# A change to a kernel

A Trainium2 kernel in raw Bass for eight cores. Each change is traced through the code before it is run; then its result is given, and at the end why.

## The inputs

From the reference program:

~~~python
kernel_name = 'mk_adaln_d1_jaxref_1024_7e81a6'
def setup_inputs(seed: int = 0):
    np.random.seed(seed)
    _w = jnp.asarray
    def _L0_attn_setup():
        import jax, jax.numpy as jnp
        import numpy as np
        K_HEADS = 16
        key = jax.random.key(seed)
        k1, k2 = jax.random.split(key)
        z = jax.random.normal(k1, (2, 2048, 1024), dtype=jnp.float32)
        W_qkv = jax.random.normal(k2, (3072, 1024), dtype=jnp.float32) * (1.0 / np.sqrt(1024))
        return {'z': z, 'W_qkv': W_qkv}
    _L0_attn_in = _L0_attn_setup()
    def _L0_ffn_setup():
        import jax, jax.numpy as jnp
        import numpy as np
        HIDDEN = 1024
        INNER = 4096
        def _weight_quant(w):
            scale = 1.0 / jnp.clip(jnp.mean(jnp.abs(w)), 1e-05)
            wq = jnp.clip(jnp.round(w * scale), -1.0, 1.0) / scale
            return w + jax.lax.stop_gradient(wq - w)
        def _act_quant(x):
            scale = 127.0 / jnp.clip(jnp.max(jnp.abs(x), axis=-1, keepdims=True), 1e-05)
            xq = jnp.clip(jnp.round(x * scale), -128.0, 127.0) / scale
            return x + jax.lax.stop_gradient(xq - x)
        def _bitlinear(x, w):
            return jnp.einsum('bsi,oi->bso', _act_quant(x), _weight_quant(w))
        key = jax.random.key(seed)
        k0, k1, k2, k3 = jax.random.split(key, 4)
        x = jax.random.normal(k0, (4, 2048, HIDDEN), dtype=jnp.float32)
        w_gate = jax.random.normal(k1, (INNER, HIDDEN), dtype=jnp.float32) / np.sqrt(HIDDEN)
        w_up = jax.random.normal(k2, (INNER, HIDDEN), dtype=jnp.float32) / np.sqrt(HIDDEN)
        w_down = jax.random.normal(k3, (HIDDEN, INNER), dtype=jnp.float32) / np.sqrt(INNER)
        return {'x': x, 'w_gate': w_gate, 'w_up': w_up, 'w_down': w_down}
    _L0_ffn_in = _L0_ffn_setup()
    _L0_c = _w((lambda *s: np.random.randn(*s).astype(np.float32) * 0.05)(8, 1024))
    _L0_wmod = _w((lambda *s: np.random.randn(*s).astype(np.float32) * 0.05)(1024, 6 * 1024) * (1024 ** -0.5))
    _d = {
        "L0_attn_z": _L0_attn_in["z"],
        "L0_attn_W_qkv": _L0_attn_in["W_qkv"],
        "L0_ffn_w_gate": _L0_ffn_in["w_gate"],
        "L0_ffn_w_up": _L0_ffn_in["w_up"],
        "L0_ffn_w_down": _L0_ffn_in["w_down"],
        "L0_c": _L0_c,
        "L0_wmod": _L0_wmod,
    }
    _x0 = _d["L0_attn_z"]
    _d["L0_attn_z"] = jax.random.normal(jax.random.fold_in(jax.random.key(seed), 1), (8, 2048, 1024), dtype=_x0.dtype)
    del _x0
    return _d
~~~

## The kernel

This version passes the check below. Parts that the changes do not touch are left out, as marked.

~~~python
import numpy as np
import concourse.bass as bass
import concourse.mybir as mybir
from collections import deque
from concourse.bass_utils import run_bass_kernel_spmd
F32 = mybir.dt.float32
BF16 = mybir.dt.bfloat16
I32 = mybir.dt.int32
FP8 = mybir.dt.float8e4
AF = mybir.ActivationFunctionType
ALU = mybir.AluOpType
AX = mybir.AxisListType.X
D, T, NH, DH, NI = 1024, 2048, 16, 64, 4096
NP = NH // 2
NDB = D // 128
RND = 1.5 * 2.0 ** 23
EPS = 1e-5
ROOT = float(127 << 22)
TOP = 320.0
NPT = 8
class Lane:
    def __init__(self, nc, eng, name):
        self.e = eng
        self.sem = nc.alloc_semaphore("done_" + name)
        self.n = 0
        self.seen = {}
    def did(self, ins):
        ins.then_inc(self.sem, 1)
        self.n += 1
        return (self.sem, self.n)
    def need(self, *toks):
        for tok in toks:
            if tok is None:
                continue
            sem, val = tok
            if self.seen.get(id(sem), 0) < val:
                self.e.wait_ge(sem, val)
                self.seen[id(sem)] = val
class Flow:
    def __init__(self, nc, name):
        self.sem = nc.alloc_semaphore("dma_" + name)
        self.n = 0
    def go(self, lane, out, in_, **kw):
        lane.e.dma_start(out=out, in_=in_, **kw).then_inc(self.sem, 16)
        self.n += 16
        return (self.sem, self.n)
    def tok(self):
        return (self.sem, self.n) if self.n else None
def build_nc():
    nc = bass.Bass("TRN2", target_bir_lowering=False)
    PE, V = Lane(nc, nc.tensor, "pe"), Lane(nc, nc.vector, "dve")
    S, G = Lane(nc, nc.scalar, "act"), Lane(nc, nc.gpsimd, "pool")
    Y = Lane(nc, nc.sync, "sp")
    def din(name, shape, dt=F32):
        return nc.dram_tensor(name, shape, dt, kind="ExternalInput").ap()
    x_d = din("x", [T, D])
    xT_d = din("xT", [D, T])
    c_d = din("c", [1, D])
    wmod_d = din("wmodT", [6 * D, D])
    wqk_d = din("wqk", [NP * 128, 2048])
    wv_d = din("wv", [4 * 128, 2048])
    wg_d = din("wg", [128, 32768])
    wu_d = din("wu", [128, 32768])
    wd_d = din("wd", [128, 32768])
    identf_d = din("identf", [128, 128])
    onesf_d = din("onesf", [128, 128])
    onesb_d = din("onesb", [128, 128], BF16)
    bswap_d = din("bswap", [128, 128], BF16)
    cst_d = din("cst", [128, 4])
    x2_d = nc.dram_tensor("x2d", [4 * NP * 128, 512], F32, kind="Internal").ap()
    td_d = nc.dram_tensor("td", [128, 32768], FP8, kind="Internal").ap()
    out_d = nc.dram_tensor("outT", [D, T], F32, kind="ExternalOutput").ap()
    base = -(-nc.sbuf_base // 32) * 32
    KB = 1024
    def at(name, kb, shape, dt):
        return nc.alloc_sbuf_tensor_at(name, shape, dt, offset=base + int(kb * KB))[:]
# ... lines 77 to 112 left out
    PT = [at("PT%d" % i, o + 2 * i, [128, 1024], BF16) for i in range(NPT)]
# ... lines 114 to 116 left out
    o = 173
    stg = [at("stg%d" % i, o + 4 * i, [128, 1024], F32) for i in range(4)]
    o = 189
    Rt = at("Rt", o, [128, 512], F32)
    Dt = at("Dt", o + 2, [128, 1024], F32)
    xr = [at("xr%d" % i, o + 6 + 2 * i, [128, 512], F32) for i in range(2)]
    sqn = [at("sqn%d" % i, o + 10 + i, [128, 512], BF16) for i in range(2)]
    yrt = at("yrt", o + 12, [128, 512], F32)
    tdo = [at("tdo%d" % i, o + 14 + i, [128, 1024], FP8) for i in range(2)]
    Dc = at("Dc", o + 16, [128, 32], F32)
# ... lines 127 to 152 left out
    psS = nc.alloc_psum_tensor("psS", [128, 2048], F32)[:]
    psV = nc.alloc_psum_tensor("psV", [128, 1024], F32)[:]
    psA, psD = psV[:, 0:512], psV[:, 512:1024]
    psP = nc.alloc_psum_tensor("psP", [128, 1024], F32)[:]
    def bankS(i):
        return psS[:, i * 512:(i + 1) * 512]
    def bankP(i):
        return psP[:, i * 512:(i + 1) * 512]
    blk = nc.Block()
    blk.__enter__()
    f_c = Flow(nc, "const")
    for dst, src in [(cst, cst_d), (ident, identf_d), (onesf, onesf_d), (onesb, onesb_d),
                     (bswap, bswap_d)]:
        f_c.go(Y, dst, src)
    t_const = f_c.go(Y, cB, bass.AP(c_d.tensor, 0, [[0, 128], [1, D]]))
    for lane in (V, S, PE, G):
        lane.need(t_const)
    t_silc = S.did(S.e.activation(cB, cB, AF.Silu))
    f_wm = [Flow(nc, "wm%d" % i) for i in range(6)]
    wm_free = [None] * 6
    wm_tok = {}
    modt = {}
    def mod_load(k):
        b = k % 6
        Y.need(wm_free[b])
        wm_tok[k] = f_wm[b].go(Y, wm[b], wmod_d[k * 128:(k + 1) * 128, :])
    mj = {"t": None}
    def mod_dot(k):
        b = k % 6
        V.need(wm_tok[k], t_silc, mj["t"])
        t = V.did(V.e.scalar_tensor_tensor(mjunk, wm[b], 1.0, cB, ALU.mult, ALU.mult,
                                           accum_out=modv[:, k:k + 1]))
        mj["t"] = wm_free[b] = modt[k] = t
    def gate_vec(dst, col):
        src = modv[:, col:col + 8]
        tq, uq = gtmp[:, 0:8], gtmp[:, 8:16]
        V.need(modt[col + 7], gate_vec_t[0])
        a = V.did(V.e.tensor_scalar(tq, src, 0.25, None, ALU.max))
        b = V.did(V.e.tensor_scalar(uq, src, -0.25, None, ALU.min))
        c_ = V.did(V.e.tensor_scalar(dst, src, 0.0, None, ALU.is_ge))
        V.need(b)
        d_ = V.did(V.e.tensor_sub(tq, tq, uq))
        V.need(d_)
        e_ = V.did(V.e.tensor_mul(dst, dst, tq))
        V.need(e_)
        gate_vec_t[0] = V.did(V.e.tensor_add(dst, dst, uq))
        return gate_vec_t[0]
    gate_vec_t = [None]
    p_free = [None, None]
    p_next = [0]
    p_one = [False]
    def take_bank(b=None):
        if b is None:
            b = 1 if p_one[0] else p_next[0] % 2
            p_next[0] += 1
        PE.need(p_free[b])
        return b
    jobs = deque()
    job_state = {"cur": None, "due": 0.0}
    def job(n, needs, mm, after, cost):
        jobs.append((n, needs, mm, after))
        job_state["due"] += cost
    def run_jobs(budget):
        used = 0.0
        while used < budget:
            if job_state["cur"] is None:
                if not jobs:
                    return used
                n, needs, mm, after = jobs.popleft()
                needs()
                job_state["cur"] = [n, 0, mm, after, take_bank()]
            cur = job_state["cur"]
            ins, cost = cur[2](cur[1], bankP(cur[4]))
            cur[1] += 1
            used += cost
            job_state["due"] -= cost
            if cur[1] == cur[0]:
                tok = PE.did(ins)
                p_free[cur[4]] = cur[3](bankP(cur[4]), tok)
                job_state["cur"] = None
        return used
    f_wqk = [Flow(nc, "wqk%d" % i) for i in range(2)]
    f_wv = Flow(nc, "wv")
    wqk_tok, wv_tok = {}, {}
    wqk_free, wv_free = [None, None], [None]
    def load_wqk(c):
        G.need(wqk_free[c % 2])
        wqk_tok[c] = f_wqk[c % 2].go(G, wqk[c % 2], wqk_d[c * 128:(c + 1) * 128, :])
    def load_wv(p):
        G.need(wv_free[0])
        wv_tok[p] = f_wv.go(G, wv, wv_d[p * 128:(p + 1) * 128, :])
    exp_tok, s_tok, av_tok = {}, {}, {}
    k_tok, q_tok, v_tok = {}, {}, {}
    sq_free = [None, None]
    sq_n = [0]
    km_tok = {}
    def half(hd):
        return slice(64 * hd, 64 * hd + 64)
    def job_qk(c, w, n):
        wt = wqk[c % 2]
        if w:
            dst = [Kz[c % 2][h][half(h), n * 512:(n + 1) * 512] for h in range(2)]
            reader = s_tok.get((c - 2) * 64 + 63)
        else:
            dst = [Qz[(4 * c + n) % 3][h][half(h), :] for h in range(2)]
            reader = s_tok.get((4 * c + n - 3) * 16 + 15)
        sb = sq_n[0] % 2
        sq_n[0] += 1
        st = {}
        def needs():
            PE.need(wqk_tok[c])
        def mm(i, bank):
            return PE.e.matmul(bank, wt[:, (w * 8 + i) * 128:(w * 8 + i + 1) * 128],
                               hA[:, i * T + n * 512:i * T + (n + 1) * 512],
                               start=(i == 0), stop=(i == 7)), 1.0
        def after(bank, tok):
            wqk_free[c % 2] = tok
            S.need(tok, sq_free[sb])
            st["sq"] = S.did(S.e.activation(sqn[sb], bank, AF.Square))
            V.need(st["sq"], reader, ones_tok)
            V.did(V.e.tensor_copy(dst[0], bank[half(0), :]))
            t = V.did(V.e.tensor_copy(dst[1], bank[half(1), :]))
            if w:
                k_tok[(c, n)] = t
            return t
        job(8, needs, mm, after, 8.0)
        def needs_n():
            PE.need(st["sq"])
        def mm_n(i, bank):
            return PE.e.matmul(bank, bswap, sqn[sb], start=True, stop=True), 1.0
        def after_n(bank, tok):
            sq_free[sb] = tok
            V.need(tok)
            if w:
                t = V.did(V.e.reduce_max(nkm[:, n:n + 1], bank, axis=AX))
                if n == 3:
                    V.need(t)
                    a = V.did(V.e.reduce_max(nkm[:, 4:5], nkm[:, 0:4], axis=AX))
                    V.need(a)
                    a = V.did(V.e.tensor_scalar(nkm[:, 5:6].bitcast(I32),
                                                nkm[:, 4:5].bitcast(I32), 0.5, ROOT,
                                                ALU.mult, ALU.add))
                    V.need(a)
                    km_tok[c] = V.did(V.e.tensor_scalar(nkm[:, 6 + c % 2:7 + c % 2], nkm[:, 5:6],
                                                        -1.0, None, ALU.mult))
                return t
            t = V.did(V.e.tensor_scalar(yrt.bitcast(I32), bank.bitcast(I32), 0.5, ROOT,
                                        ALU.mult, ALU.add))
            V.need(t, km_tok[c])
            col = nkm[:, 6 + c % 2:7 + c % 2]
            qz = Qz[(4 * c + n) % 3]
            V.did(V.e.tensor_scalar(qz[0][64:65, :], yrt[64:65, :], col[64:65, :], TOP,
                                    ALU.mult, ALU.add))
            q_tok[(c, n)] = V.did(V.e.tensor_scalar(qz[1][0:1, :], yrt[0:1, :], col[0:1, :], TOP,
                                                    ALU.mult, ALU.add))
            return t
        return lambda: job(1, needs_n, mm_n, after_n, 1.0)
    def job_v(p, u):
        def needs():
            PE.need(wv_tok[p])
        def mm(i, bank):
            k, db = i // 8, i % 8
            kt = 2 * u + k
            return PE.e.matmul(bank[:, k * 256:(k + 1) * 256],
                               hA[:, db * T + kt * 128:db * T + (kt + 1) * 128],
                               wv[:, db * 256:(db + 1) * 256],
                               start=(db == 0), stop=(db == 7)), 0.5
        def after(bank, tok):
            wv_free[0] = tok
            for j in range(2):
                c = 2 * p + j
                V.need(tok, av_tok.get((c - 3) * 64 + 63), ones_tok)
                dst = Vt[c % 3][:, u * 512:(u + 1) * 512].rearrange(
                    "p (k h e) -> p k h e", k=2, h=2)[:, :, :, 0:64]
                src = bank.rearrange("p (k j h e) -> p k j h e", k=2, j=2, h=2)[:, :, j, :, :]
                t = V.did(V.e.tensor_copy(dst, src))
                v_tok[(c, u)] = t
            return t
        job(16, needs, mm, after, 8.0)
    for i in range(3):
        G.did(G.e.memset(Vt[i], 1.0))
    for i in range(3):
        for h in range(2):
            G.did(G.e.memset(Qz[i][h], 0.0))
    for i in range(2):
        for h in range(2):
            ones_tok = G.did(G.e.memset(Kz[i][h], 0.0))
            G.need(ones_tok)
            row = 64 * (1 - h)
            ones_tok = G.did(G.e.memset(Kz[i][h][row:row + 1, :], 1.0))
            G.need(ones_tok)
    load_wqk(0)
    load_wv(0)
    load_wqk(1)
    f_x = [Flow(nc, "x%d" % i) for i in range(8)]
    x_tok, x_free = {}, [None] * 8
    def x_load(t):
        Y.need(x_free[t % 8])
        x_tok[t] = f_x[t % 8].go(Y, xin[t % 8], x_d[t * 128:(t + 1) * 128, :])
    for k in range(6):
        mod_load(k)
    for t in range(4):
        x_load(t)
    bankS_free = [None] * 4
    bns_t = [None]
    stat_t, norm_t = {}, {}
    def stats(n):
# ... lines 360 to 373 left out
        bns_t[0] = stat_t[n] = V.did(V.e.scalar_tensor_tensor(
            rstd[:, 8:12], mu4, -1.0, rstd[:, 4:8], ALU.mult, ALU.mult))
    def normalize(n):
        S.need(stat_t[n])
        for i in range(4):
            xs = xin[(n * 4 + i) % 8]
            norm_t[n] = S.did(S.e.activation(xs, xs, AF.Identity, scale=rstd[:, 4 + i:5 + i],
                                             bias=rstd[:, 8 + i:9 + i]))
    def turn(n):
        PE.need(norm_t[n])
        last = [None, None]
        for db in range(8):
            b = db % 4
# ... lines 387 to 392 left out
            dst = hA[:, db * T + n * 512:db * T + (n + 1) * 512]
            if db % 2 or db == 4:
                S.need(tp, t_avec)
                bankS_free[b] = last[0] = S.did(S.e.activation(
                    dst, bankS(b), AF.Identity, scale=avec[:, db:db + 1], bias=modv[:, db:db + 1]))
            else:
                V.need(tp, t_avec)
                bankS_free[b] = last[1] = V.did(V.e.tensor_scalar(
                    dst, bankS(b), avec[:, db:db + 1], modv[:, db:db + 1], ALU.mult, ALU.add))
        for i in range(4):
            x_free[(n * 4 + i) % 8] = tp
# ... lines 404 to 406 left out
        if n == 1:
            for k in range(16, 22):
                mod_load(k)
        PE.need(last[0], last[1])
    def project(n):
        norm_k = job_qk(0, 1, n)
        job_v(0, 2 * n)
        norm_k()
        norm_q = job_qk(0, 0, 0) if n == 3 else None
        job_v(0, 2 * n + 1)
        if norm_q:
            norm_q()
        run_jobs(1e9)
# ... lines 420 to 424 left out
    stats(0)
    normalize(0)
    for k in range(12, 16):
        mod_dot(k - 6)
        mod_load(k)
    for k in range(10, 16):
        mod_dot(k)
    V.need(modt[15])
    t_avec = V.did(V.e.tensor_scalar(avec, modv[:, 8:16], 1.0, None, ALU.add))
    turn(0)
    for n in range(4):
        if n < 3:
            stats(n + 1)
            normalize(n + 1)
        project(n)
        if n < 3:
            turn(n + 1)
    f_st = [Flow(nc, "stg%d" % i) for i in range(4)]
    st_free = [None] * 4
    st_n = [0]
    tern_tok = {}
    mean_tok = [None, None, None]
    p1_last = [None]
    f_td = [Flow(nc, "tdo%d" % i) for i in range(2)]
    bg = deque()
    def piece_mean(m, k):
        src = (wg_d, wu_d, wd_d)[m]
        st = {}
        def load():
            b = st["b"] = st_n[0] % 4
            st_n[0] += 1
            Y.need(st_free[b])
            st["t"] = f_st[b].go(Y, stg[b], src[:, k * 1024:(k + 1) * 1024])
        def red():
            b = st["b"]
            V.need(st["t"])
            st_free[b] = mean_tok[m] = V.did(V.e.reduce_sum(
                macc[:, m * 32 + k:m * 32 + k + 1], stg[b], axis=AX, apply_absolute_value=True))
        return load, [red]
    def piece_tern(m, k):
        src = (wg_d, wu_d, wd_d)[m]
        st = {}
        def load():
            b = st["b"] = st_n[0] % 4
            st_n[0] += 1
            Y.need(st_free[b])
            st["t"] = f_st[b].go(Y, stg[b], src[:, k * 1024:(k + 1) * 1024])
        def p1():
            b = st["b"]
            G.need(st["t"], scale_tok[m])
            t = G.did(G.e.tensor_scalar(stg[b], stg[b], mstat[:, 4 * m + 1:4 * m + 2], RND,
                                        ALU.mult, ALU.add))
            G.need(t)
            st["p1"] = G.did(G.e.tensor_scalar(stg[b], stg[b], RND + 1.0, RND - 1.0,
                                               ALU.min, ALU.max))
        def p2():
            b = st["b"]
            if m < 2:
                dst = (tg, tu)[m][:, k * 1024:(k + 1) * 1024]
            else:
                dst = tdo[k % 2]
                V.need(f_td[k % 2].tok())
            V.need(st["p1"])
            if m == 0:
                V.need(x_free[7])
            t = V.did(V.e.tensor_scalar(dst, stg[b], -RND, None, ALU.add, saturate=False))
            st_free[b] = tern_tok[(m, k)] = t
            if m == 2:
                Y.need(t)
                f_td[k % 2].go(Y, td_d[:, k * 1024:(k + 1) * 1024], tdo[k % 2])
        return load, [p1, p2]
    scale_tok = [None, None, None]
    def job_scale(m):
        ms = mstat[:, 4 * m:4 * m + 4]
        def needs():
            V.need(mean_tok[m])
            t = V.did(V.e.reduce_sum(ms[:, 2:3], macc[:, m * 32:(m + 1) * 32], axis=AX))
            PE.need(t)
        def mm(i, bank):
            return PE.e.matmul(bank[:, 0:1], onesf, ms[:, 2:3], start=True, stop=True), 0.5
        def after(bank, tok):
            V.need(tok)
            t = V.did(V.e.tensor_scalar(ms[:, 0:1], bank[:, 0:1], 1.0 / (NI * D), 1e-5,
                                        ALU.mult, ALU.max))
            V.need(t)
            scale_tok[m] = V.did(V.e.reciprocal(ms[:, 1:2], ms[:, 0:1]))
            return t
        jobs.appendleft((1, needs, mm, after))
        job_state["due"] += 0.5
    def piece_mod(k):
        return (lambda: mod_load(k)), [lambda: mod_dot(k)]
    def vec_b():
        V.need(modt[39])
        vb_tok[0] = V.did(V.e.tensor_scalar(bvec, modv[:, 32:40], 1.0, None, ALU.add))
    vb_tok = [None]
    gv_tok = {}
    for m in range(2):
        for k in range(32):
            bg.append(piece_mean(m, k))
    bg.append((lambda: None, [lambda: job_scale(0)]))
    for k in range(24, 48):
        bg.append(piece_mod(k))
    bg.append((lambda: job_scale(1), [vec_b]))
    for m in range(2):
        for k in range(32):
            bg.append(piece_tern(m, k))
    for k in range(32):
        bg.append(piece_mean(2, k))
    bg.append((lambda: None, [lambda: job_scale(2)]))
    for k in range(32):
        bg.append(piece_tern(2, k))
    later = deque()
    def bg_tick(step, start=None):
        for _ in range(len(later)):
            when, part = later.popleft()
            if when <= step:
                part()
            else:
                later.append((when, part))
        if start and bg:
            load, parts = bg.popleft()
            load()
            for i, part in enumerate(parts):
                later.append((step + start + 3 * i, part))
    f_xr = [Flow(nc, "xr%d" % i) for i in range(2)]
    f_x2 = [Flow(nc, "x2s%d" % i) for i in range(2)]
    xr_tok = {}
    x2_tok = {}
    av_free = [None]
    den_free = [None]
    s_free = [None, None]
    def load_xr(g):
        c, q = g // 4, g % 4
        b = g % 2
        Y.need(f_x2[b].tok())
        xr_tok[g] = f_xr[b].go(Y, xr[b], xT_d[c * 128:(c + 1) * 128, q * 512:(q + 1) * 512])
    def emit_scores(s):
        g, kt = s // 16, s % 16
        c, q = g // 4, g % 4
        b = s % 2
        PE.need(s_free[b], k_tok[(c, kt // 4)], q_tok[(c, q)])
        for hd in range(2):
            ins = PE.e.matmul(bankS(2 * b + hd), Kz[c % 2][hd][:, kt * 128:(kt + 1) * 128],
                              Qz[g % 3][hd], start=True, stop=True)
        s_tok[s] = PE.did(ins)
    def emit_exp(s):
        b = s % 2
        S.need(s_tok[s], av_tok.get(s - NPT))
        exp_tok[s] = s_free[b] = S.did(S.e.activation(
            PT[s % NPT], psS[:, b * 1024:(b + 1) * 1024], AF.Exp, scale=0.125))
    def emit_av(s):
        g, kt = s // 16, s % 16
        c = g // 4
        if kt == 0:
            PE.need(av_free[0])
        PE.need(exp_tok[s], v_tok[(c, kt // 2)])
        for hd in range(2):
            vo = (kt * 2 + hd) * 128
            ins = PE.e.matmul((psA, psD)[hd], Vt[c % 3][:, vo:vo + 128],
                              PT[s % NPT][:, hd * 512:(hd + 1) * 512],
                              start=(kt == 0), stop=(kt == 15))
        av_tok[s] = PE.did(ins)
        if kt == 15:
            finish_group(g)
    rest = deque()
    def finish_group(g):
        lo, hi = slice(0, 64), slice(64, 128)
        V.need(av_tok[g * 16 + 15])
        t = V.did(V.e.transpose(Dt[hi, :], psV[hi, :]))
        V.need(t)
        t = V.did(V.e.reciprocal(Dc[hi, :], Dt[hi, :].rearrange("p (j i) -> p j i", i=32)[:, :, 0]))
        V.need(t)
        rest.append(lambda: divide(g, t))
    def divide(g, t):
        lo, hi = slice(0, 64), slice(64, 128)
        t = V.did(V.e.transpose(Dt[hi, :].rearrange("p (j i) -> p j i", i=32),
                                Dc[hi, :].unsqueeze(2).broadcast_to([64, 32, 32])))
        V.need(t)
        V.did(V.e.tensor_tensor(Rt[lo, :], psA[lo, :], Dt[hi, 0:512], ALU.mult))
        t = V.did(V.e.tensor_tensor(Rt[hi, :], psD[lo, :], Dt[hi, 512:1024], ALU.mult))
        av_free[0] = den_free[0] = t
        rest.append(lambda: add_residual(g, t))
    def add_residual(g, t):
        c, q = g // 4, g % 4
        b = g % 2
        V.need(t, xr_tok[g], gv_tok["a"])
        t = V.did(V.e.scalar_tensor_tensor(xr[b], Rt, gav[:, c:c + 1], xr[b], ALU.mult, ALU.add))
        Y.need(t)
        x2_tok[(c, q)] = f_x2[b].go(Y, x2_d[(q * NP + c) * 128:(q * NP + c + 1) * 128, :], xr[b])
        if g + 2 < 32:
            load_xr(g + 2)
    f_x2n = Flow(nc, "x2n")
    hq_tok, hq_free = {}, [None, None]
    al_tok = {}
    ln = {"x2n_free": None, "lb": [None, None], "lq": [None, None], "lam": None, "dg1": None}
    al_free = [None, None]
    def bc3(ap2, rep):
        return ap2.unsqueeze(1).broadcast_to([128, rep, ap2.shape[1]])
    def norm2_stages(g):
        q, off = g // 2, (g % 2) * 256
        st = {}
        x3 = x2n.rearrange("p (c t) -> p c t", c=8)
        def load():
            for c in range(NP):
                Y.need(x2_tok[(c, q)])
            Y.need(ln["x2n_free"], wqk_free[0], wqk_free[1])
            src = bass.AP(x2_d.tensor, q * NP * 128 * 512 + off,
                          [[512, 128], [128 * 512, NP], [1, 256]])
            st["x"] = f_x2n.go(Y, x3, src)
        def cast(j):
            def f():
                b = j % 2
                S.need(st["x"], ln["lb"][b], ln["lq"][b])
                S.e.activation(lb[b], x2n[:, j * 512:(j + 1) * 512], AF.Copy)
                st["c%d" % j] = S.did(S.e.activation(lq[b], x2n[:, j * 512:(j + 1) * 512],
                                                     AF.Square))
            return f
        def stat(j):
            def f():
# ... lines 644 to 648 left out
                for k in range(2):
                    PE.e.matmul(bank[:, 0:256], onesb, lb[b][:, k * 256:(k + 1) * 256],
                                start=(j == 0 and k == 0), stop=False)
                for k in range(2):
                    ins = PE.e.matmul(bank[:, 256:512], onesb, lq[b][:, k * 256:(k + 1) * 256],
                                      start=False, stop=(j == 3 and k == 1))
                ln["lb"][b] = ln["lq"][b] = st["mm"] = PE.did(ins)
            return f
        def var():
            bank = bankP(st["b"])
            V.need(st["mm"])
            t = V.did(V.e.tensor_scalar(lmu, bank[:, 0:256], 1.0 / D, None, ALU.mult))
            V.need(t)
            t = V.did(V.e.tensor_mul(lrs, lmu, lmu))
            V.need(t)
            t = V.did(V.e.scalar_tensor_tensor(lvr, bank[:, 256:512], 1.0 / D, lrs,
                                               ALU.mult, ALU.subtract))
            p_free[st["b"]] = t
            S.need(t)
            st["sd"] = S.did(S.e.activation(lvr, lvr, AF.Sqrt, bias=cst[:, 0:1]))
        def apply1():
            V.need(st["sd"])
            t = V.did(V.e.reciprocal(lrs, lvr))
            V.need(t)
            a = V.did(V.e.tensor_mul(lmu, lmu, lrs))
            t = V.did(V.e.tensor_tensor(x3, x3, bc3(lrs, 8), ALU.mult))
            V.need(a, t)
            st["n"] = V.did(V.e.tensor_tensor(x3, x3, bc3(lmu, 8), ALU.subtract))
        def affine():
            S.need(st["n"], vb_tok[0])
            for c in range(8):
                sl = x2n[:, c * 256:(c + 1) * 256]
                t = S.did(S.e.activation(sl, sl, AF.Identity, scale=bvec[:, c:c + 1],
                                         bias=modv[:, 24 + c:25 + c]))
            st["h"] = t
        def absmax():
            V.need(st["h"], ln["lam"])
            st["am"] = V.did(V.e.tensor_reduce(lam, x2n.rearrange("p (c t) -> p t c", c=8),
                                               AX, ALU.max, apply_absolute_value=True))
        def maxT():
            b = st["b2"] = take_bank(0)
# ... lines 690 to 699 left out
            V.need(t)
            t = V.did(V.e.tensor_scalar(mm1, mm1, EPS, None, ALU.max))
            V.need(t)
            t = V.did(V.e.reciprocal(sc1[:, 0:2], mm1))
            V.need(t)
            t = V.did(V.e.tensor_scalar(sc1[:, 0:2], sc1[:, 0:2], 127.0, None, ALU.mult))
            V.need(scale_tok[0])
            t = V.did(V.e.tensor_scalar(sc1[:, 2:4], mm1, mstat[:, 0:1], 1.0 / 127.0,
                                        ALU.mult, ALU.mult))
            V.need(t, ln["dg1"])
            for k in range(4):
                t = V.did(V.e.tensor_scalar(dg1[:, k * 128:(k + 1) * 128], ident,
                                            sc1[:, k:k + 1], None, ALU.mult))
            st["dg"] = t
        def spread():
# ... lines 715 to 718 left out
                                  dg1[:, k * 128:(k + 1) * 128], start=True, stop=True)
            ln["dg1"] = t = PE.did(ins)
            V.need(t, al_free[g % 2])
            al_tok[g] = V.did(V.e.tensor_copy(alB[g % 2], bankP(b)[:, 256:512]))
            V.need(st["h"])
            t = V.did(V.e.tensor_tensor(x3, x3, bc3(bankP(b)[:, 0:256], 8), ALU.mult))
            p_free[b] = t
            V.need(t, hq_free[g % 2])
            hq_tok[g] = ln["x2n_free"] = V.did(V.e.tensor_scalar(
                hq[g % 2], x2n, RND, RND, ALU.add, ALU.subtract))
        return [load, lambda: None, cast(0), cast(1),
                lambda: (stat(0)(), cast(2)()), lambda: (stat(1)(), cast(3)()),
                stat(2), stat(3), var, apply1, affine, absmax, maxT, spread]
    gv = {"done": False}
    load_xr(0)
    load_xr(1)
    for k in range(16, 24):
        mod_dot(k)
        if k < 18:
            mod_load(k + 6)
    gv_tok["a"] = gate_vec(gav, 16)
    def queue_group(c, q):
        todo = [(c, 0, q + 1)] if q < 3 else []
        if c + 1 < NP:
            todo += [(c + 1, 1, n) for n in ((0,), (1,), (2, 3), ())[q]]
            todo += [(c + 1, 0, 0)] if q == 3 else []
        more = [((c + 1) // 2, 2 * q + u) for u in range(2)] if c % 2 and c + 1 < NP else []
        norm = None
        for t in todo:
            nxt = job_qk(*t)
            if norm:
                norm()
            norm = nxt
        for i, t in enumerate(more):
            job_v(*t)
            if norm and i == 0:
                norm()
                norm = None
        if norm:
            norm()
    LAST = 32 * 16
    av_due = deque(range(LAST))
    def due(s):
        return (s // 16) * 16 + 5.5 + 0.76 * (s % 16)
    side = deque()
    step = 0
    while av_due:
        s = step
        if s < LAST:
            g, kt = s // 16, s % 16
            c, q = g // 4, g % 4
            if kt == 0:
                run_jobs(1e9)
                queue_group(c, q)
                if q == 3 and c + 2 < NP:
                    load_wqk(c + 2)
                if q == 0 and c % 2 == 0 and c + 2 < NP:
                    load_wv((c + 2) // 2)
            emit_scores(s)
            emit_exp(s)
        while av_due and due(av_due[0]) <= s and av_due[0] <= s - 2:
            emit_av(av_due.popleft())
        if s < LAST:
            run_jobs(job_state["due"] / max(1, 15 - kt))
        if rest:
            rest.popleft()()
        if s >= 31 * 16:
            if not side and (0 not in hq_tok) and not gv["done"]:
                gv["done"] = True
                p_one[0] = True
                side.extend(norm2_stages(0))
            if side:
                side.popleft()()
        bg_tick(s, 7 if (s % 16) in (0, 3, 5, 8, 11, 13) else None)
        step += 1
    while rest:
        rest.popleft()()
    while side:
        side.popleft()()
    for _ in range(30):
        bg_tick(step)
        step += 1
    run_jobs(1e9)
    gv_tok["b"] = gate_vec(gbv, 40)
    f_dt = [Flow(nc, "dt%d" % i) for i in range(4)]
    f_xo = [Flow(nc, "xo%d" % i) for i in range(3)]
    f_out = [Flow(nc, "out%d" % i) for i in range(3)]
    dt_tok, xo_tok = {}, {}
    dt_free = [None] * 4
    g_free, u_free = [None, None], [None, None]
    sg_free = [None, None, None]
    gup_tok = {}
    mab_tok = {}
    gq_tok = {}
    gq_free = [None, None]
    gm_tok, gm_free = {}, [None, None]
    ff = {"s2": None, "s2free": None, "vq": [None, None], "mab_free": None, "dg2": None,
          "mab1": None}
    att_end = [av_tok[LAST - 1], exp_tok[LAST - 1], st_free]
    def run_side(n):
        for _ in range(n):
            if side:
                side.popleft()()
    def emit_A(g, hook):
        gb = gup[g % 2]
        PE.need(hq_tok[g])
        if g == 0:
            PE.need(exp_tok[LAST - 1], exp_tok[LAST - 2])
            V.need(f_x2[0].tok(), f_x2[1].tok())
        def second(i):
            b = i % 2
            V.need(st_a[i][1], st_a[i][0])
            if i == 0:
                V.need(gq_free[g % 2])
            gs = gb[:, i * 512:(i + 1) * 512]
            t = V.did(V.e.tensor_tensor(gs, sg[i % 3], bankS(2 + b), ALU.mult))
            u_free[b] = t
            gup_tok[(g, i)] = t
            S.need(t)
            st_b[i] = S.did(S.e.activation(sg[i % 3], gs, AF.Abs))
        def third(i):
            V.need(st_b[i])
            if i == 0:
                V.need(ff["mab_free"])
                t = V.did(V.e.tensor_copy(mab, sg[i % 3]))
            else:
                V.need(mab_tok[g])
                t = V.did(V.e.tensor_max(mab, mab, sg[i % 3]))
            sg_free[i % 3] = mab_tok[g] = t
        st_b = {}
        st_a = {}
        for i in range(16):
# ... lines 851 to 871 left out
            ty = V.did(V.e.tensor_tensor(
                sg[i % 3].rearrange("p (o t) -> p o t", o=2),
                bankS(b).rearrange("p (o t) -> p o t", o=2), bc3(alB[g % 2], 2), ALU.mult))
            g_free[b] = al_free[g % 2] = ty
            S.need(ty)
# ... lines 877 to 885 left out
    def quant_stages(g):
        gb, gqb = gup[g % 2], gq[g % 2]
        st = {}
        def comb():
            V.need(mab_tok[g], ff["mab1"])
            st["m"] = ff["mab_free"] = V.did(V.e.tensor_max(mab1, mab[:, 0:256], mab[:, 256:512]))
        def maxT():
# ... lines 893 to 903 left out
            V.need(t)
            t = V.did(V.e.tensor_scalar(m2, m2, EPS, None, ALU.max))
            V.need(t)
            t = V.did(V.e.reciprocal(s2, m2))
            V.need(t)
            t = V.did(V.e.tensor_scalar(s2, s2, 127.0, None, ALU.mult))
            a = V.did(V.e.tensor_mul(gm, m2, m1[:, 2 * g:2 * g + 2]))
            V.need(a, scale_tok[1], scale_tok[2])
            a = V.did(V.e.tensor_scalar(gm, gm, mstat[:, 4:5], mstat[:, 8:9], ALU.mult, ALU.mult))
            V.need(a)
            a = V.did(V.e.tensor_scalar(gm, gm, 1.0 / (127.0 * 127.0), None, ALU.mult))
            V.need(a, ff["dg2"])
            for k in range(4):
                t = V.did(V.e.tensor_scalar(dg2[:, k * 128:(k + 1) * 128], ident,
                                            sc2[:, 2 + k:3 + k], None, ALU.mult))
            st["dg"] = t
        def spread():
            b = take_bank(1)
            PE.need(st["dg"])
            for k in range(4):
                ins = PE.e.matmul(bankP(b)[:, k * 128:(k + 1) * 128], onesf,
                                  dg2[:, k * 128:(k + 1) * 128], start=True, stop=True)
            ff["dg2"] = t = PE.did(ins)
            V.need(t, gm_free[g % 2])
            st["s2"] = V.did(V.e.tensor_copy(s2B, bankP(b)[:, 0:256]))
            p_free[b] = gm_tok[g] = V.did(V.e.tensor_copy(gmB[g % 2], bankP(b)[:, 256:512]))
        def quant(i):
            def f():
                b = i % 2
                V.need(st["s2"], ff["vq"][b])
                t = V.did(V.e.tensor_tensor(
                    vq[b].rearrange("p (o t) -> p o t", o=2),
                    gb[:, i * 512:(i + 1) * 512].rearrange("p (o t) -> p o t", o=2),
                    bc3(s2B, 2), ALU.mult))
                S.need(t)
                t = S.did(S.e.activation(vq[b], vq[b], AF.Identity, bias=cst[:, 1:2]))
                S.need(t)
                ff["vq"][b] = gq_tok[(g, i)] = S.did(S.e.activation(
                    gqb[:, i * 1024:i * 1024 + 512], vq[b], AF.Identity, bias=cst[:, 2:3]))
# ... lines 943 to 962 left out
    def emit_C(g, hook, nxt):
        gqb = gq[g % 2]
        for dp in range(4):
# ... lines 966 to 968 left out
            for k in range(2):
# ... lines 970 to 972 left out
                for oc in range(32):
                    if k == 0 and oc % 2 == 0:
                        PE.need(gq_tok[(g, oc // 2)])
                    ins = PE.e.matmul(bank[:, k * 256:(k + 1) * 256],
# ... lines 977 to 986 left out
            for k in range(2):
                d = 2 * dp + k
                t = V.did(V.e.scalar_tensor_tensor(
                    ot[b][:, k * 256:(k + 1) * 256], bank[:, k * 256:(k + 1) * 256],
                    gbv[:, d:d + 1], gmB[g % 2], ALU.mult, ALU.mult))
            (av_free, den_free)[b][0] = gm_free[g % 2] = t
            tok, xb = xo_tok[(g, dp)]
            G.need(t, tok)
            t = G.did(G.e.tensor_tensor(xo[xb], xo[xb], ot[b], ALU.add))
            cp["ot"][b] = t
            Y.need(t)
# ... lines 998 to 1001 left out
    def hook_A(i):
        run_side(2)
        if bg or later:
            bg_tick(step + 6 * hook_n[0], 5 if bg else None)
            run_jobs(1e9)
            hook_n[0] += 1
    hook_n = [0]
    def drain_side():
        while side:
            side.popleft()()
    def mixed(a, b):
        a, b = deque(a), deque(b)
        while a or b:
            if a:
                side.append(a.popleft())
            if b:
                side.append(b.popleft())
    def next_loads(g):
        def nxt(dp):
            if dp < 3:
                c_loads(g, dp + 1)
            elif g < 7:
                c_loads(g + 1, 0)
        return nxt
# ... lines 1026 to 1029 left out
    emit_A(1, hook_A)
    while bg or later:
        hook_A(0)
    c_loads(0, 0)
    for g in range(1, 8):
        drain_side()
        mixed(quant_stages(g), norm2_stages(g + 2) if g + 2 < 8 else [])
        emit_C(g - 1, lambda _: run_side(1), next_loads(g - 1))
        if g < 7:
# ... lines 1039 to 1046 left out
def kernel(L0_attn_z, L0_attn_W_qkv, L0_ffn_w_gate, L0_ffn_w_up, L0_ffn_w_down,
# ... lines 1048 to 1051 left out
    B = z.shape[0]
    ac = np.ascontiguousarray
    W = np.asarray(L0_attn_W_qkv, f32).reshape(NP, 2, 3, DH, NDB, 128)
    W = W.transpose(2, 0, 5, 4, 1, 3).reshape(3, NP, 128, NDB, 128)
    wqk = ac(np.stack([W[0], W[1]], axis=2).reshape(NP * 128, 2048))
    wv = ac(W[2].reshape(4, 2, 128, NDB, 128).transpose(0, 2, 3, 1, 4).reshape(4 * 128, 2048))
    def ffn_in(w):
        return ac(np.asarray(w, f32).reshape(32, 128, NDB, 128).transpose(3, 0, 2, 1)
                  .reshape(128, 32768))
# ... lines 1061 to 1065 left out
    shared = {
# ... lines 1067 to 1070 left out
        "cst": np.tile(np.array([[EPS, RND, -RND, 0.0]], f32), (128, 1)),
    }
    if "nc" not in _cache:
        _cache["nc"] = build_nc()
    nc = _cache["nc"]
    in_maps = []
    for b in range(B):
# ... lines 1078 to 1080 left out
        m["c"] = ac(np.asarray(L0_c[b], f32).reshape(1, D))
        in_maps.append(m)
    res = run_bass_kernel_spmd(nc, in_maps, core_ids=list(range(B)))
    out = np.stack([ac(np.asarray(r["outT"]).T) for r in res.results])
    return out.astype(np.float32)
~~~

## The check

Each version is built for the chip and then run in the instruction-level simulator with its race detector on. The run must end, and the outputs must be finite and agree with the reference within bounds. A version can fail by a data race, a semaphore race, a deadlock, NaN or inf, wrong values, a read of memory that it has not written, or a refusal by the build. The simulator fills memory that was never written with NaN and refuses most reads of bytes that still belong to an earlier tile. The race detector takes semaphore waits and drains, with what follows from them, as order. Queue order serves between TensorE's matmuls and transposes, except in the row-tile case below; on another engine it does not order a compute instruction's write after an earlier compute instruction's read, whatever the distance. It also counts as data races, when nothing orders them, two engines on one PSUM bank and 32-partition quadrant, reads included; two matmuls from different row tiles of one tiling mode into one bank and quadrant; and two Pool instructions in which different Q7 cores both read or both write the same 16 partitions, the cores being counted from each operand's start partition. A wait on an engine's compute instruction covers its earlier compute instructions. Most reads of SBUF or PSUM bytes last written under another tensor's name are refused, padding included.

## Change 1, to the kernel above

~~~diff
--- before.py
+++ after.py
@@ -17,6 +17,7 @@
 EPS = 1e-5
 ROOT = float(127 << 22)
 TOP = 320.0
+BANK_GAP = 2
 NPT = 8
 class Lane:
     def __init__(self, nc, eng, name):
@@ -199,12 +200,13 @@
         return gate_vec_t[0]
     gate_vec_t = [None]
     p_free = [None, None]
-    p_next = [0]
+    p_end = [-9, -9]
+    now = [0]
+    p_order = []
     p_one = [False]
     def take_bank(b=None):
         if b is None:
-            b = 1 if p_one[0] else p_next[0] % 2
-            p_next[0] += 1
+            b = 1 if p_one[0] or p_end[1] < p_end[0] else 0
         PE.need(p_free[b])
         return b
     jobs = deque()
@@ -218,6 +220,8 @@
             if job_state["cur"] is None:
                 if not jobs:
                     return used
+                if budget < 1e6 and now[0] - min(p_end) < BANK_GAP:
+                    return used
                 n, needs, mm, after = jobs.popleft()
                 needs()
                 job_state["cur"] = [n, 0, mm, after, take_bank()]
@@ -229,6 +233,8 @@
             if cur[1] == cur[0]:
                 tok = PE.did(ins)
                 p_free[cur[4]] = cur[3](bankP(cur[4]), tok)
+                p_end[cur[4]] = now[0] if budget < 1e6 else now[0] + 1e-3 * len(p_order)
+                p_order.append(cur[4])
                 job_state["cur"] = None
         return used
     f_wqk = [Flow(nc, "wqk%d" % i) for i in range(2)]
@@ -246,6 +252,7 @@
     sq_free = [None, None]
     sq_n = [0]
     km_tok = {}
+    yrt_free, tern_row = [None], [None]
     def half(hd):
         return slice(64 * hd, 64 * hd + 64)
     def job_qk(c, w, n):
@@ -296,15 +303,18 @@
                     km_tok[c] = V.did(V.e.tensor_scalar(nkm[:, 6 + c % 2:7 + c % 2], nkm[:, 5:6],
                                                         -1.0, None, ALU.mult))
                 return t
+            V.need(yrt_free[0])
             t = V.did(V.e.tensor_scalar(yrt.bitcast(I32), bank.bitcast(I32), 0.5, ROOT,
                                         ALU.mult, ALU.add))
-            V.need(t, km_tok[c])
+            G.need(t, km_tok[c], tern_row[0])
             col = nkm[:, 6 + c % 2:7 + c % 2]
             qz = Qz[(4 * c + n) % 3]
-            V.did(V.e.tensor_scalar(qz[0][64:65, :], yrt[64:65, :], col[64:65, :], TOP,
-                                    ALU.mult, ALU.add))
-            q_tok[(c, n)] = V.did(V.e.tensor_scalar(qz[1][0:1, :], yrt[0:1, :], col[0:1, :], TOP,
-                                                    ALU.mult, ALU.add))
+            G.need(yrt_free[0])
+            a = G.did(G.e.tensor_scalar(qz[0][64:65, :], yrt[64:65, :], col[64:65, :], TOP,
+                                        ALU.mult, ALU.add))
+            G.need(a)
+            q_tok[(c, n)] = yrt_free[0] = G.did(G.e.tensor_scalar(
+                qz[1][0:1, :], yrt[0:1, :], col[0:1, :], TOP, ALU.mult, ALU.add))
             return t
         return lambda: job(1, needs_n, mm_n, after_n, 1.0)
     def job_v(p, u):
@@ -471,12 +481,12 @@
             st["t"] = f_st[b].go(Y, stg[b], src[:, k * 1024:(k + 1) * 1024])
         def p1():
             b = st["b"]
-            G.need(st["t"], scale_tok[m])
+            G.need(st["t"], scale_tok[m], yrt_free[0])
             t = G.did(G.e.tensor_scalar(stg[b], stg[b], mstat[:, 4 * m + 1:4 * m + 2], RND,
                                         ALU.mult, ALU.add))
             G.need(t)
-            st["p1"] = G.did(G.e.tensor_scalar(stg[b], stg[b], RND + 1.0, RND - 1.0,
-                                               ALU.min, ALU.max))
+            st["p1"] = tern_row[0] = G.did(G.e.tensor_scalar(
+                stg[b], stg[b], RND + 1.0, RND - 1.0, ALU.min, ALU.max))
         def p2():
             b = st["b"]
             if m < 2:
@@ -534,18 +544,27 @@
     for k in range(32):
         bg.append(piece_tern(2, k))
     later = deque()
+    rest, rest_end = deque(), [-9]
+    under, credit, ahead = [0], [0], [7]
     def bg_tick(step, start=None):
+        quiet = not rest and step > rest_end[0] + 1
         for _ in range(len(later)):
-            when, part = later.popleft()
-            if when <= step:
+            when, part, last = later.popleft()
+            if when <= step and quiet:
                 part()
+                under[0] -= last
             else:
-                later.append((when, part))
-        if start and bg:
+                later.append((when, part, last))
+        if start:
+            credit[0] += 1
+            ahead[0] = start
+        if credit[0] and bg and under[0] < 4:
+            credit[0] -= 1
+            under[0] += 1
             load, parts = bg.popleft()
             load()
             for i, part in enumerate(parts):
-                later.append((step + start + 3 * i, part))
+                later.append((step + ahead[0] + 3 * i, part, i == len(parts) - 1))
     f_xr = [Flow(nc, "xr%d" % i) for i in range(2)]
     f_x2 = [Flow(nc, "x2s%d" % i) for i in range(2)]
     xr_tok = {}
@@ -586,7 +605,6 @@
         av_tok[s] = PE.did(ins)
         if kt == 15:
             finish_group(g)
-    rest = deque()
     def finish_group(g):
         lo, hi = slice(0, 64), slice(64, 128)
         V.need(av_tok[g * 16 + 15])
@@ -765,6 +783,7 @@
     while av_due:
         s = step
         if s < LAST:
+            now[0] = s
             g, kt = s // 16, s % 16
             c, q = g // 4, g % 4
             if kt == 0:
@@ -782,6 +801,7 @@
             run_jobs(job_state["due"] / max(1, 15 - kt))
         if rest:
             rest.popleft()()
+            rest_end[0] = s
         if s >= 31 * 16:
             if not side and (0 not in hq_tok) and not gv["done"]:
                 gv["done"] = True
@@ -789,7 +809,7 @@
                 side.extend(norm2_stages(0))
             if side:
                 side.popleft()()
-        bg_tick(s, 7 if (s % 16) in (0, 3, 5, 8, 11, 13) else None)
+        bg_tick(s, 9 if (s % 16) in (0, 3, 5, 8, 11, 13) else None)
         step += 1
     while rest:
         rest.popleft()()
~~~

### Trace

1. The diff, in order.
 - `BANK_GAP`, `p_end`, `now`, `p_order`: choice of PSUM bank psP 0/1 for jobs, and a pause in `run_jobs` when the budget is below 1e6.
 - `yrt_free`, `tern_row`: tokens on G.
 - `after_n`: the two bias rows of Qz (row 64 of `qz[0]`, row 0 of `qz[1]`) move from V to G; `q_tok` becomes a G token.
 - `p1`: also waits on `yrt_free[0]` and sets `tern_row[0]`.
 - `bg_tick`: `quiet`, `under` (at most 4 pieces open), `credit`, `ahead`; touches stg0..3, wm, mstat and the timing of every piece.
 - main loop: `now[0] = s`, `rest_end[0] = s`, start 9 instead of 7.

2. Banks. Can the new choice reuse a bank too early? `take_bank` still runs `PE.need(p_free[b])`, and `p_free` is set from the evacuating token at each job's end. Trip 1: both `p_end` are -9, so bank 0. Then `p_end[0]` is about 0, so bank 1; then 0 again because 0.000 < 0.001. With `p_one` set, only bank 1. The wait closes this for either choice.

3. Does the pause starve a needed job? `run_jobs(1e9)` at `kt == 0` ignores the gap, so K, Q and V jobs queued in one group are emitted before the next. Closed for these.

4. Qz rows on G. SBUF operands all start at partition 64 or 0, and pointer scalar plus immediate is the form `p1` already uses. G waits on `t`, which follows V's copies into Qz, and those waited on `reader`. So `q_tok` covers the copies for PE, and the old scores are ordered before the row writes. V rewrites `yrt` only after `V.need(yrt_free[0])`. `nkm` column 6 + c%2 is rewritten for c+2 only after Q job (c+1, 0), whose `yrt` write waited on G's last read for c. Closed.

5. Q7 cores. A one-row operand at 64 is served by core 0, while a full-height p1 serves 64..79 with core 4. The Trainium skill (GPSIMD engine reference) says consecutive Pool instructions are not a barrier between cores. `G.need(t, km_tok[c], tern_row[0])` covers p1 before row; `yrt_free[0]` in `p1` covers row before p1; `G.need(a)` separates the two rows. The initial memsets end in `G.need(ones_tok)`. Closed.

6. stg slots. `load` reads `st_free[b]` when traced, so a slot's previous piece must have traced its last part. With `under < 4` and completion in order, piece n loads only after n-4 ended. Could a one-part mean overtake a two-part tern? That is tested with the schedule below.

7. Timetable of `bg_tick`. The last AV of group g comes at 16g + 16.9, so step 16(g+1)+1. `rest` then holds work, and `rest_end` is offset 2, so offsets 1, 2, 3 are not quiet and parts due there run at 4. One-part pieces last 9 steps: loads at 0, 4, 5, 8, 11, 13 in steady state, six per group (3 slips to 4 because four are open). The first 90 pieces (64 means, scale0, 24 mods, scale1) therefore fill groups 0 to 14, and tern(0,0) loads at step 240.

8. Tern pieces last 12 steps. From 240: loads at offsets 0, 4, 5, 8, then 11 is blocked until 12, when the first ends; 13 is blocked until 16. Next group: 16, 20, 21, 24, 28. That is five per group, with credit growing by one. The 64 terns: t60 at 432, t63 at 440. mean(2,0) loads at 444, its part at 453; t63 ends at 452, so no overtaking. Step 6 closes here.

9. Means of m = 2, offsets from 432: loads at 12, 16, 20, 21, 22, 25, 29, 30, 31, 36, 38, 39, 40, 45, 47, 48, 52, 54, 56, 57, 61, 63, 68, 69, 70, 72, 77, 78, 79: 29 means by step 511. Credits allow it: 192 issued, 183 spent. A looser bound agrees: 64 terns at no more than 4 per 12 steps need 192 steps, and 32 means at 4 per 9 need about 72, so the scale2 part cannot run before roughly 515.

10. What happens after 511? In the loop `run_jobs` is under `if s < LAST`, so its last call is at 511. Steps 512 and 513 finish AV; step 512 adds one credit (193). Then `while rest`, `while side`, and `for _ in range(30): bg_tick(step)` covers 514 to 543, with `run_jobs(1e9)` only after it. Printed lines show no job run inside.

11. Tail by hand. `rest_end` is 513, so 514 is not quiet; at 515 the mean due at 513 ends and mean 29 loads (part 524). Then 518 loads mean 30, 519 mean 31, 520 the scale2 piece (part 529), 524 tern(2,0) with p1 at 533 and p2 at 536. Loads used through tern(2,0): 188 of 193 credits. At 529 `job_scale(2)` only does `jobs.appendleft(...)`; `scale_tok[2]` stays None.

12. At 533 `p1` traces `G.need(st["t"], scale_tok[m], yrt_free[0])` with m = 2. `need` skips None, and G then reads `mstat[:, 9:10]`. The printed writer of that column is `reciprocal(ms[:, 1:2], ms[:, 0:1])` in the job's `after`, traced after step 543. terns 1, 2 and 3 (loaded 527, 528, 529) do the same at 536, 537, 538.

13. Is it a race or a read of unwritten bytes? The p2 parts of those four come at 536 to 541, each with `V.need(st["p1"])` on V, before V's later writes of mstat 8 and 9. So V's write is ordered after G's reads: the read certainly precedes the write. The unmodified timing loaded scale2 at 496 with its part at 503, and a `run_jobs` at 504, well before tern(2,0).

14. Weighing. The row moves, banks, Q7 cores and slots close. The cap of four slows terns and pushes scale2 into the tail, where no job runs before p1 of tern(2,0). On every schedule G reads the never-written `mstat` column 9, NaN in the simulator; if it went undetected, NaN or wrong down weights would follow. The layout lines of mstat are left out, but the printed code has no earlier write of that column. The forecast is a read of unwritten memory.

Verdict before the run: it reads memory that it has not written, or goes out of bounds (chance of passing: 6 in 100).

### Result

The version read memory that it had not written, or went out of bounds.

~~~text
RuntimeError: Attempt to read data for sbuf tensor mstat_58 (id: 21) accessed memory that's uninitialized
~~~

## Trying a fix

Steps 10 to 12 found this: `mstat_58` is the `mstat` whose column 9 `p1` of `piece_tern(2, 0)` reads while `scale_tok[2]` is None. The repair tried here runs the job queued by `job_scale(2)` inside the 30-step tail, as `hook_A` already does after each `bg_tick`.

~~~diff
--- before.py
+++ after.py
@@ -818,4 +818,5 @@
     for _ in range(30):
         bg_tick(step)
+        run_jobs(1e9)
         step += 1
     run_jobs(1e9)
~~~

At 529 the scale job is emitted right after its tick, so `scale_tok[2]` exists before `p1` at 533. All 32 means have been traced by 528. `side` is empty, `p_one` selects bank 1, and `take_bank` waits on its last reader. The budget of 1e9 passes over the bank pause. The remaining pieces drain in `hook_A` with slots in order. What stays open is a hidden second fault in the moved rows or in left-out lines. Chance of passing: 87 in 100.

The patched version passed the check.

The run confirms that running queued jobs in the tail lets the check pass; the patched version was not run on a chip. The patch cures the fault and gives up no part of the change. The last `run_jobs(1e9)` after the loop now finds no job queued. `p1` still skips a `None` token, so the cure rests on the timetable. Steps 512 and 513 of the main loop also run no jobs, which matters only if a later timetable queues a scale job from the tick of step 511 on and traces a `p1` that needs its token before the `run_jobs` of step 514.

## Why change 1 failed

The rule that decides the case is in the code: `need` skips `None`, and a token exists only once its producer has been traced. A `G.need` built before that emits no wait.

In the kernel above, fixed starts loaded scale2 at 496, with its part at 503 and a `run_jobs` at 504, before `p1` at 506.

A chip would be harmed too: `p2` on V waits for that `p1`, so V's later write cannot precede G's read, and four pieces of `wd` would be scaled by stale bytes (values not run).

The trace in hindsight. One clause of step 13 does not hold: in the kernel above the `run_jobs` at 504 is not well before tern(2,0), which loads at 499 and has its `p1` at 506, two steps later; this does not change the forecast. Steps 10 to 12 decided it. The recount agrees: 90 pieces by step 239, tern(0,0) at 240, t63 at 440, 29 means of m = 2 by 511, scale2 at 520, tern(2,0) at 524 as load 188 of 193 credits. The result settles the doubt of step 13 in favour of a read of unwritten bytes, and step 14's caveat about the left-out layout lines. The closings on banks, Qz rows and Q7 cores are consistent with the pass of the patched version, which keeps those lines.

To carry over. When a change throttles or delays queued work in a kernel that skips `None` tokens, recount the trace-time schedule to its tail and check that each producer is traced before the consumer that asks for its token.
